# A change to a kernel

A Trainium2 kernel in Tile for eight cores. Each change is traced through the code before it is run; then its result is given, and at the end why.

## The inputs

From the reference program:

~~~python
kernel_name = 'mk_hybrid_d1_jaxref_r8_67a14b'
~~~

The reference program's inputs, by name, type and shape, before any split over the cores:

~~~text
L0_attn_a_x: bfloat16 [2, 2048, 128]
L0_attn_a_norm_w: bfloat16 [128]
L0_attn_a_in_proj_w: bfloat16 [772, 128]
L0_attn_a_conv_w: bfloat16 [256, 4]
L0_attn_a_conv_b: bfloat16 [256]
L0_attn_a_A_log: bfloat16 [4]
L0_attn_a_D: bfloat16 [4]
L0_attn_a_dt_bias: bfloat16 [4]
L0_attn_a_out_proj_w: bfloat16 [128, 256]
L0_attn_b_Wq: bfloat16 [128, 128]
L0_attn_b_Wk: bfloat16 [128, 128]
L0_attn_b_Wv: bfloat16 [128, 128]
L0_attn_b_Wo: bfloat16 [128, 128]
L0_ffn_norm_g: bfloat16 [128]
L0_ffn_norm_b: bfloat16 [128]
L0_ffn_slot_g: bfloat16 [128]
L0_ffn_slot_b: bfloat16 [128]
L0_ffn_scale: bfloat16 [1]
L0_ffn_slot_embeds: bfloat16 [16, 64, 128]
L0_ffn_Wg: bfloat16 [16, 128, 256]
L0_ffn_bg: bfloat16 [16, 256]
L0_ffn_Wu: bfloat16 [16, 128, 256]
L0_ffn_bu: bfloat16 [16, 256]
L0_ffn_Wd: bfloat16 [16, 256, 128]
L0_ffn_bd: bfloat16 [16, 128]
~~~

## The kernel

This version passes the check below. Parts that the changes do not touch are left out, as marked.

~~~python
import numpy as np
import ml_dtypes
from concourse import masks, mybir
import concourse.bass as bass
A = mybir.ActivationFunctionType
O = mybir.AluOpType
AX = mybir.AxisListType
BF = mybir.dt.bfloat16
F32 = mybir.dt.float32
ALL8 = [list(range(8))]
EXPSET = "natural_log_exp_and_others"
NEGBIG = -30000.0
def input_shard_spec():
    e8 = ("core_a", "core_b", "hbm")
    return {
        "L0_attn_a_x": ("core_a", ("core_b", "hbm"), None),
        "L0_ffn_slot_embeds": (e8, None, None),
        "L0_ffn_Wg": (e8, None, None),
        "L0_ffn_bg": (e8, None),
        "L0_ffn_Wu": (e8, None, None),
        "L0_ffn_bu": (e8, None),
        "L0_ffn_Wd": (e8, None, None),
        "L0_ffn_bd": (e8, None),
    }
# ... lines 25 to 35 left out
    off, parts, at = {}, [], 0
# ... lines 37 to 42 left out
def _sels():
    sel = np.zeros((4, 640))
    for i in range(4):
        sel[i, i * 128:(i + 1) * 128] = 1
    sel[0, 512:576] = 1
    sel[1, 576:640] = 1
    return sel.astype(ml_dtypes.bfloat16)
def _table():
    t = np.zeros((8, 36), np.float32)
    for p in range(8):
        q, b = p % 4, p // 4
        if q:
            t[p, p - 1] = 1
        for j in range(4):
            for i in range(4):
                t[p, 8 + j * 4 + i] = 1.0 if j < i < q else 0.0
            t[p, 24 + j] = 0.0 if j < q else NEGBIG
            t[p, 28 + 4 * b + j] = 1.0 if j < q else 0.0
    return t
def kernel(tc, ins, outs):
    nc = tc.nc
    V, S, G, P = nc.vector, nc.scalar, nc.gpsimd, nc.tensor
    out = outs[0]
    I = lambda n: ins["L0_" + n]
# ... lines 67 to 75 left out
    ):
# ... lines 77 to 79 left out
        def T(shape, dt=BF, name=None):
            cnt[0] += 1
            return sb.tile(shape, dt, name=name or f"t{cnt[0]}")
        def PS1(shape, dt=F32):
            cnt[0] += 1
            return pp.tile(shape, dt, name=f"p{cnt[0]}", tag="b1", bufs=nb1[0])
        def PS2(shape, dt=F32):
            cnt[0] += 1
            return pp.tile(shape, dt, name=f"p{cnt[0]}", tag="b2", bufs=2)
        def PSA():
            cnt[0] += 1
            return pp.tile([128, 512], F32, name=f"p{cnt[0]}", tag="acc", bufs=2)
        def PSL(shape, dt=F32):
            cnt[0] += 1
            return pp.tile(shape, dt, name=f"p{cnt[0]}", tag="L", bufs=4)
        mm = lambda o, l, r, s=True, e=True: P.matmul(o, lhsT=l, rhs=r, start=s, stop=e)
        def gather(dst, src, pattern="R p f -> S p R f", a2a=False):
            with tc.collective(replica_groups=ALL8, shared_outs=[dst], sems=1) as cc:
                kw = {"rearrange": pattern} if a2a else {"repeat": pattern}
                inc = cc.remote_dma_broadcast_einops(dst, src, remote_sem=cc.sems[0], **kw)
                cc.wait_inc(cc.sems[0], inc, acquire=[dst])
# ... lines 101 to 104 left out
        cst = T([128, cdata.shape[1]], BF, "cst")
# ... lines 106 to 108 left out
        def col(dst, src, q=nc.sync):
            q.dma_start(out=dst, in_=src)
# ... lines 111 to 118 left out
        cb = T([128, 4], F32, "cb")
        E1, E2 = 1e-5, 1e-6
# ... lines 121 to 124 left out
        ident = idt[:]
        tbl = T([128, 36], F32, "tbl")
        G.dma_start(out=tbl[:], in_=tdram[bass.ds(pid, 1), :].broadcast_to([128, 36]))
# ... lines 128 to 130 left out
        G.dma_start(out=se[:], in_=I("ffn_slot_embeds")[:, :, :].rearrange("e s d -> (e s) d"))
# ... lines 132 to 139 left out
        sels = T([4, 640], BF, "sels")
# ... lines 141 to 143 left out
        wd = T([128, 2, 2, 128], BF, "wd")
# ... lines 145 to 150 left out
        bdr = T([2, 128], BF, "bdr")
# ... lines 152 to 155 left out
        K = {n: cst[:, a:a + w] for n, (a, w) in coff.items()}
        def stats_j(st, mv, xt, j):
            V.bn_stats(st[:, j, :], xt[:, j, :])
            V.bn_aggr(mv[:, j, :], st[:, j, :])
        def stats(xt):
            st = T([128, 4, 6], F32)
            mv = T([128, 4, 2], F32)
            for j in range(4):
                stats_j(st, mv, xt, j)
            return mv
        def rsq(var, n, mult, bias):
            ln = T([128, n], F32)
            r = T([128, n], F32)
            S.activation(ln[:], var, A.Ln, bias=bias, scale=mult)
            S.activation(r[:], ln[:], A.Exp, scale=-0.5)
            return r
        def normed(xt, mv, r):
            xh = T([128, 4, 129], BF)
            G.memset(xh[:, :, 128:129], 1.0)
            nmr = T([128, 4], F32)
            V.scalar_tensor_tensor(nmr[:], mv[:, :, 0], -1.0, r[:], op0=O.mult, op1=O.mult)
            for j in (0, 2):
                V.tensor_scalar(xh[:, j, 0:128], xt[:, j, :], mv[:, j, 0:1], r[:, j:j + 1], op0=O.subtract, op1=O.mult)
            for j in (1, 3):
                S.activation(xh[:, j, 0:128], xt[:, j, :], A.Identity, bias=nmr[:, j:j + 1], scale=r[:, j:j + 1])
            return xh
        def transposed(xh):
            pt = PS1([128, 4, 128], BF)
            for j in range(4):
                P.transpose(pt[:, j, :], xh[:, j, 0:128], ident)
            return pt
        with tc.psum_pool(name="ps1", bufs=1) as pp:
            mv0 = stats(x0)
            r2 = rsq(mv0[:, :, 1], 4, 1.0 + E2, cb[:, 1:2])
            xn = normed(x0, mv0, r2)
            pt = transposed(xn)
            xnT = T([128, 515], BF, "xnT")
            xnt = xnT[:, 3:515]
            hsend = T([128, 4], BF, "hsend")
            V.tensor_copy(hsend[:], pt[:, :, 127])
            V.tensor_copy(xnt.rearrange("p (a b) -> p b a", b=4), pt[:])
            hrec = T([128, 8, 4], BF, "hrec")
            gather(hrec[:], hsend[:])
# ... lines 199 to 201 left out
            nw = nwb[:]
            pd = PS1([128, 4], BF)
            P.transpose(pd[:], wdt[:], ident[0:4, 0:4])
            wdtT = T([128, 4], BF, "wdtT")
            V.tensor_scalar(wdtT[:], pd[:], nw, None, op0=O.mult)
            pw = PS1([128, 512], BF)
            for i, c in enumerate([0, 1, 4, 5]):
                P.transpose(pw[:, 128 * i:128 * i + 128], win[:, c, :], ident)
            wT = T([128, 4, 128], BF, "wT")
            V.tensor_scalar(wT[:].rearrange("p a b -> p (a b)"), pw[:], nw, None, op0=O.mult)
# ... lines 212 to 216 left out
            for c in range(2):
                for k in range(4):
                    V.tensor_scalar(dg[:, c, k, :], ident, cwf[:, c, k:k + 1], None, op0=O.mult)
                    mm(px[:, c, k, :], win[:, 2 + c, :], dg[:, c, k, :])
            for c in range(2):
                S.activation(wx[:, c], px[:, c], A.Copy, scale=nw)
            nA = T([128, 4], F32, "nA")
            S.activation(nA[:], alog[:, 0, :], A.Exp)
            pdt = PS1([128, 4, 4])
            for j in range(4):
                mm(pdt[:, j, :], xnt[:, 128 * j:128 * j + 128], wdtT[:])
            u = T([128, 4, 4], F32)
            V.tensor_tensor(u[:], pdt[:], alog[:, 1, :].unsqueeze(1).broadcast_to([128, 4, 4]), op=O.add)
            ua = T([128, 4, 4], F32)
            S.activation(ua[:], u[:], A.Abs)
            S.activation(ua[:], ua[:], A.Exp, scale=-1.0)
            S.activation(ua[:], ua[:], A.Ln, bias=1.0)
            dt = T([128, 4, 4], F32, "dt")
            V.scalar_tensor_tensor(dt[:], u[:], 0.0, ua[:], op0=O.max, op1=O.add)
            a = T([128, 4, 4], BF, "a")
            V.scalar_tensor_tensor(a[:], dt[:], -1.0, nA[:].unsqueeze(1).broadcast_to([128, 4, 4]), op0=O.mult, op1=O.mult)
            pbt = PS1([128, 4, 128])
            for j in range(4):
                mm(pbt[:, j, :], xnt[:, 128 * j:128 * j + 128], wT[:, 2, :])
            Btok = T([128, 4, 128], BF, "Btok")
            S.copy(Btok[:], pbt[:])
            pb = PS1([128, 512])
            mm(pb[:], wT[:, 2, :], xnt)
            BT = T([128, 512], BF, "BT")
            S.copy(BT[:], pb[:])
            pc = PS1([128, 512])
            mm(pc[:], wT[:, 3, :], xnt)
            CT = T([128, 512], BF, "CT")
            V.tensor_copy(CT[:], pc[:])
            ones = K["tri"][:, 128:256]
            tri = K["tri"][:, 0:128]
            pW = PS1([128, 4, 4, 4])
            mm(pW[:], K["suf"], a[:].unsqueeze(2).broadcast_to([128, 4, 4, 4]), True, False)
            for m in range(1, 4):
                mm(pW[:, 0:m, m:4, :], ones, a[:, m, :].unsqueeze(1).unsqueeze(1).broadcast_to([128, m, 4 - m, 4]), False, m == 3)
            W = T([128, 4, 4, 4], F32, "W")
            S.activation(W[:], pW[:], A.Exp)
            WD = T([128, 4, 4], F32, "WD")
            V.tensor_tensor(WD[:], W[:, :, 3, :], dt[:], op=O.mult)
            pT = PS1([128, 4])
            for j in range(4):
                mm(pT[:], ones, a[:, j, :], j == 0, j == 3)
# ... lines 264 to 266 left out
            hm2 = T([128, 3], F32)
            V.tensor_reduce(hm2[:], hm1[:], axis=AX.X, op=O.add)
            V.tensor_copy(xnT[:, 0:3], hm2[:])
            cvf = T([128, 4], F32, "cvf")
            V.tensor_copy(cvf[:, 0:2], convb[:])
            for hh in range(2):
                V.tensor_copy(cvf[64 * hh:64 * hh + 64, 2:4], alog[64 * hh:64 * hh + 64, 2, hh::2])
            xcT = T([128, 2, 512], BF, "xcT")
            zs = T([128, 2, 512], BF, "zs")
# ... lines 276 to 279 left out
            for c in range(2):
                for i, k in enumerate([3, 2, 1, 0]):
                    mm(pxc[:, c, :], wx[:, c, k, :], xnT[:, k:k + 512], i == 0, i == 3)
                S.activation(xcT[:, c, :], pxc[:, c, :], A.Silu, bias=cvf[:, c:c + 1])
            S.activation(zs[:], pz[:], A.Silu)
            S.preload_act_table_set(EXPSET)
            pxt = PS1([128, 4, 2, 128], BF)
            for c in range(2):
                for j in range(4):
                    P.transpose(pxt[:, j, c, :], xcT[:, c, 128 * j:128 * j + 128], ident)
            pxv = pxt[:].rearrange("p j c (g d) -> p (j c g) d", g=2)
            dxe = T([128, 4, 4, 64], BF, "dxe")
            V.tensor_tensor(dxe[:].rearrange("p j h d -> p (j h) d"), pxv,
                            WD[:].rearrange("p j h -> p (j h)").unsqueeze(2).broadcast_to([128, 16, 64]), op=O.mult)
            pS = PS1([128, 256])
            for j in range(4):
                mm(pS[:], Btok[:, j, :], dxe[:, j].rearrange("p h d -> p (h d)"), j == 0, j == 3)
# ... lines 297 to 309 left out
            for j in range(1, 4):
                G.tensor_tensor(dxl[j - 1][:], dtx[:, 0:j], W[:, 0:j, j - 1, :].unsqueeze(3).broadcast_to([128, j, 4, 64]), op=O.mult)
            pG = PS1([128, 4, 128])
            for j in range(4):
                mm(pG[:, j, :], BT[:, 128 * j:128 * j + 128], CT[:, 128 * j:128 * j + 128])
            Gs = T([128, 4, 128], BF, "Gs")
            V.tensor_copy(Gs[:], pG[:])
            M = T([128, 4, 4, 128], BF, "M")
            py = PS2([128, 2, 512])
            for j in range(4):
                pL = PS1([128, 4, 128])
                mm(pL[:], K["ntri"], a[:, j, :].unsqueeze(2).broadcast_to([128, 4, 128]), True, False)
                mm(pL[:], ident, K["neg"].unsqueeze(1).broadcast_to([128, 4, 128]), False, False)
                for h in range(4):
                    mm(pL[:, h, :], a[:, j, h:h + 1].broadcast_to([128, 128]), tri, False, h == 3)
                Ej = T([128, 4, 128], BF)
                S.activation(Ej[:], pL[:], A.Exp)
# ... lines 327 to 338 left out
            Hl = T([128, 3, 256], BF, "Hl")
            S.copy(Hl[:], pH[:, 0:3, :])
            for j in range(4):
                for h in range(4):
# ... lines 343 to 351 left out
            for c in range(2):
                V.scalar_tensor_tensor(ya[:, c, :], xcT[:, c, :], cvf[:, 2 + c:3 + c], py[:, c, :], op0=O.mult, op1=O.add)
            V.tensor_tensor(ya[:], ya[:], zs[:], op=O.mult)
            pyl = PS2([128, 2, 512])
# ... lines 356 to 360 left out
            V.memset(yb[:, :, 0:128], 0.0)
            po = PS1([128, 2, 128], BF)
            for c in range(2):
                P.transpose(po[:, c, :], wout[:, 128 * c:128 * c + 128], ident)
            woT = T([128, 2, 128], BF, "woT")
            S.copy(woT[:], po[:])
            r1 = rsq(mv0[:, :, 1], 4, 1.0, cb[:, 0:1])
            rp = T([128, 4], F32)
            nm = T([128, 4], F32)
            V.tensor_scalar(rp[:], r1[:], 1.0, None, op0=O.add)
            V.scalar_tensor_tensor(nm[:], mv0[:, :, 0], -1.0, r1[:], op0=O.mult, op1=O.mult)
            xres = T([128, 4, 128], F32, "xres")
            for j in range(4):
                G.tensor_scalar(xres[:, j, :], x0[:, j, :], rp[:, j:j + 1], nm[:, j:j + 1], op0=O.mult, op1=O.add)
            V.tensor_copy(vf[:, 1:6], vec[:, 1:6])
            st = T([128, 6], F32)
            smv = T([128, 2], F32)
            V.bn_stats(st[:], se[:])
            V.bn_aggr(smv[:], st[:])
            sr = rsq(smv[:, 1:2], 1, 1.0, cb[:, 0:1])
            seh = T([128, 128], BF)
            V.tensor_scalar(seh[:], se[:], smv[:, 0:1], sr[:], op0=O.subtract, op1=O.mult)
            pse = PS1([128, 128], BF)
            P.transpose(pse[:], seh[:], ident)
            sgb = T([128, 2], F32)
            V.scalar_tensor_tensor(sgb[:], vf[:, 3:5], -1.0, vf[:, 5:6].broadcast_to([128, 2]), op0=O.mult, op1=O.mult)
            seT1 = T([128, 128], BF, "seT1")
            V.tensor_scalar(seT1[:], pse[:], sgb[:, 0:1], sgb[:, 1:2], op0=O.mult, op1=O.add)
            seT = T([128, 8, 128], BF, "seT")
            gather(seT[:], seT1[:])
# ... lines 391 to 397 left out
            for r_ in range(8):
                G.tensor_scalar(lmask[:, r_, :], ident, tbl[:, 28 + r_:29 + r_], None, op0=O.mult)
            pq = PS1([128, 4, 128], BF)
            for i in range(4):
                P.transpose(pq[:, i, :], wqkvo[:, i, :], ident)
            laT = T([128, 4, 128], BF, "laT")
            V.tensor_copy(laT[:], pq[:])
            Tl = srec[:, bass.ds(bat * 4, 4), 256:264].bitcast(F32)
            wm = T([128, 3, 4, 4], F32)
            V.tensor_tensor(wm[:], Tl.rearrange("p i h -> p h i").unsqueeze(1).broadcast_to([128, 3, 4, 4]),
                            tbl[:, 8:20].rearrange("p (j i) -> p j i", i=4).unsqueeze(2).broadcast_to([128, 3, 4, 4]), op=O.mult)
            wsum = T([128, 3, 4], F32)
            V.tensor_reduce(wsum[:], wm[:], axis=AX.X, op=O.add)
            V.tensor_tensor(wsum[:], wsum[:], tbl[:, 24:27].unsqueeze(2).broadcast_to([128, 3, 4]), op=O.add)
            wx3 = T([128, 3, 4], F32)
            S.activation(wx3[:], wsum[:], A.Exp)
# ... lines 414 to 417 left out
            hwf = hw[:].rearrange("p j h d -> p j (h d)")
            V.tensor_tensor(hin[:], hwf[:, 0, :], hwf[:, 1, :], op=O.add)
            V.tensor_tensor(hin[:], hin[:], hwf[:, 2, :], op=O.add)
            pyc = PS2([128, 2, 512])
            yc = T([128, 2, 512], BF, "yc")
            pO = [PS1([128, 128]) for _ in range(4)]
            str4 = lambda t_, c, j: t_[:, c, :].rearrange("p (a b) -> p b a", b=4)[:, j, :]
            for j in range(4):
                for i, (s_, c) in enumerate((s_, c) for s_ in (ya, yb) for c in range(2)):
                    mm(pO[j][:], str4(s_, c, j), woT[:, c, :], i == 0, False)
            for c in range(2):
                mm(pyc[:, c, :], hin[:, 128 * c:128 * c + 128], CT[:])
                V.tensor_tensor(yc[:, c, :], pyc[:, c, :], Rc[:, c, :], op=O.mult)
            x1 = T([128, 4, 128], F32, "x1")
            for j in range(4):
                for c in range(2):
                    mm(pO[j][:], str4(yc, c, j), woT[:, c, :], False, c == 1)
            st1 = T([128, 4, 6], F32)
            mv1 = T([128, 4, 2], F32)
            for j in range(4):
                V.tensor_tensor(x1[:, j, :], pO[j][:], xres[:, j, :], op=O.add)
                stats_j(st1, mv1, x1, j)
        ALLE = {mybir.EngineType.DVE, mybir.EngineType.PE}
        tri64 = K["tri64"]
        zrow = kvp[0:1, 0, 0:128]
        nat = lambda ap: ap.rearrange("p (a b) -> p b a", b=4)
        def ln_pairs(xin, mv, emit_x, mult, bias, tag, wide=True):
            xh = T([128, 4, 129], BF, tag + "xh")
            if wide:
                G.memset(xh[:, :, 128:129], 1.0)
            nmr = T([128, 4], F32)
            ln = T([128, 4], F32)
            r = T([128, 4], F32)
            pt = PS1([128, 4, 128], BF)
            for q in range(2):
                s = slice(2 * q, 2 * q + 2)
                emit_x(2 * q)
                emit_x(2 * q + 1)
                S.activation(ln[:, s], mv[:, s, 1], A.Ln, bias=bias, scale=mult)
                S.activation(r[:, s], ln[:, s], A.Exp, scale=-0.5)
            for q in range(2):
                s = slice(2 * q, 2 * q + 2)
                V.scalar_tensor_tensor(nmr[:, s], mv[:, s, 0], -1.0, r[:, s], op0=O.mult, op1=O.mult)
                for j in (2 * q, 2 * q + 1):
                    if j % 2 == 0:
                        V.tensor_scalar(xh[:, j, 0:128], xin[:, j, :], mv[:, j, 0:1], r[:, j:j + 1], op0=O.subtract, op1=O.mult)
                    else:
                        S.activation(xh[:, j, 0:128], xin[:, j, :], A.Identity, bias=nmr[:, j:j + 1], scale=r[:, j:j + 1])
                for j in (2 * q, 2 * q + 1):
                    P.transpose(pt[:, j, :], xh[:, j, 0:128], ident)
            return xh, pt
        def ffn(xin, mv, emit_x, tag, last=False):
            xh, pt = ln_pairs(xin, mv, emit_x, 1.0 + E1, cb[:, 2:3], tag)
            xaT = T([128, 512], BF, tag + "xaT")
            for q in range(2):
                V.tensor_scalar(xaT[:, 256 * q:256 * q + 256], pt[:, 2 * q:2 * q + 2, :].rearrange("p b a -> p (b a)"),
                                vf[:, 1:2], vf[:, 2:3], op0=O.mult, op1=O.add)
            snf = T([128, 8, 66], F32, tag + "snd")
            snd = snf[:].bitcast(BF)
            seF = seT[:].rearrange("p a b -> p (a b)")
            Ls, Pms, pTs, PTs, pDs = {}, {}, {}, {}, {}
            def logit(t):
                Ls[t] = PSL([128, 512])
                mm(Ls[t][:], seT[:, t, :], xaT[:])
            def copyPT(t):
                PTs[t] = sb.tile([128, 4, 128], BF, name=f"PT{tag}{t}", tag="PT", bufs=3)
                if t in (2, 5):
                    S.copy(PTs[t][:], pTs[t][:])
                else:
                    V.tensor_copy(PTs[t][:], pTs[t][:])
            def disp(t):
                q, i = t // 2, t % 2
                if i == 0:
                    pDs[q] = PSA()[:, 0:258].rearrange("p (i f) -> p i f", i=2)
                for j in range(4):
                    mm(pDs[q][:, i, :], PTs[t][:, j, :], xh[:, j, :], j == 0, j == 3)
                if i:
                    e = S.copy if q < 3 else V.tensor_copy
                    e(snd[:, 2 * q:2 * q + 2, 0:128], pDs[q][:, :, 0:128])
                    (S.copy if q == 3 else V.tensor_copy)(snf[:, 2 * q:2 * q + 2, 64:65], pDs[q][:, :, 128:129])
            for t in range(4):
                logit(t)
            for s in range(10):
                if s < 8:
                    V.tensor_reduce(snf[:, s, 65:66], Ls[s][:], axis=AX.X, op=O.min)
                    Pms[s] = sb.tile([128, 512], BF, name=f"Pm{tag}{s}", tag="Pm", bufs=3)
                    S.activation(Pms[s][:], Ls[s][:], A.Exp, bias=snf[:, s, 65:66], scale=-1.0)
                if s >= 2:
                    copyPT(s - 2)
                    disp(s - 2)
                if s < 8:
                    pTs[s] = PS1([128, 4, 128], BF)
                    for j in range(4):
                        P.transpose(pTs[s][:, j, :], Pms[s][:, 128 * j:128 * j + 128], ident)
                if s + 4 < 8:
                    logit(s + 4)
            rf = T([128, 8, 66], F32, tag + "rcv")
            gather(rf[:], snf[:], "R p S f -> S p R f", True)
            rcv = rf[:].bitcast(BF)
            den = T([128, 4], F32)
            ngh = T([128, 4, 2], F32)
            ng = T([128, 4], F32)
            dnh = T([128, 4, 2], F32)
            CTk = T([128, 8, 4, 128], BF, tag + "CTk")
            pL, Cm, pC = {}, {}, {}
            def c_logit(j):
                for i in range(2):
                    pL[j, i] = PSL([128, 512])
                    mm(pL[j, i][:], xaT[:, 128 * j:128 * j + 128], seF[:, 512 * i:512 * i + 512])
            def c_max(j):
                for i in range(2):
                    V.tensor_reduce(ngh[:, j, i:i + 1], pL[j, i][:], axis=AX.X, op=O.min)
                V.tensor_tensor(ng[:, j:j + 1], ngh[:, j, 0:1], ngh[:, j, 1:2], op=O.min)
            def c_exp(j):
                Cm[j] = sb.tile([128, 8, 128], BF, name=f"Cm{tag}{j}", tag="Cm", bufs=2)
                for i in range(2):
                    S.activation(Cm[j][:, 4 * i:4 * i + 4, :].rearrange("p a b -> p (a b)"), pL[j, i][:], A.Exp, bias=ng[:, j:j + 1],
                                 scale=-1.0, accum_out=dnh[:, j, i:i + 1])
            def c_tr(j):
                pC[j] = PS1([128, 8, 128], BF)
                for t in range(8):
                    P.transpose(pC[j][:, t, :], Cm[j][:, t, :], ident)
            def c_out(j, e):
                (V.tensor_copy if e is V else S.copy)(CTk[:, :, j, :], pC[j][:])
            c_logit(0)
            c_logit(1)
            c_max(0)
            c_exp(0)
            c_max(1)
            c_tr(0)
            c_out(0, V)
            nM = T([128, 2], F32)
            nmv = rf[:, :, 65].rearrange("p (b r) -> p b r", b=2)
            V.tensor_reduce(nM[:], nmv, axis=AX.X, op=O.min)
            w = T([128, 2, 4], F32)
            V.tensor_tensor(w[:], nM[:].unsqueeze(2).broadcast_to([128, 2, 4]), nmv, op=O.subtract)
            S.activation(w[:], w[:], A.Exp)
            c_exp(1)
            c_logit(2)
            c_logit(3)
            ws = T([128, 2, 4], F32)
            V.tensor_tensor(ws[:], w[:], rf[:, :, 64].rearrange("p (b r) -> p b r", b=2), op=O.mult)
            dn = T([128, 2], F32)
            V.tensor_reduce(dn[:], ws[:], axis=AX.X, op=O.add)
            V.reciprocal(dn[:], dn[:])
            wn = T([128, 2, 4], F32)
            V.tensor_tensor(wn[:], w[:], dn[:].unsqueeze(2).broadcast_to([128, 2, 4]), op=O.mult)
            rw = T([128, 2, 4, 128], BF, tag + "rw")
            pSl = PS1([128, 2, 128])
            for b in range(2):
                V.tensor_tensor(rw[:, b], rcv[:, 4 * b:4 * b + 4, 0:128], wn[:, b].unsqueeze(2).broadcast_to([128, 4, 128]), op=O.mult)
                for r_ in range(4):
                    mm(pSl[:, b, :], rw[:, b, r_, :], ident, r_ == 0, r_ == 3)
            S.preload_act_table_set("gelu_and_others")
            sT = T([128, 2, 2, 64], BF, tag + "sT")
            pg = PSA()[:].rearrange("p (a b) -> p a b", a=4)
            pu = PSA()[:].rearrange("p (a b) -> p a b", a=4)
            mm(pg, bgu[:, 0, :], sels[0:4, 0:512], True, False)
            mm(pu, bgu[:, 1, :], sels[0:4, 0:512], True, False)
            for b in range(2):
                V.tensor_scalar(sT[:, :, b, :], pSl[:, b, :].rearrange("p (e s) -> p e s", e=2), vf[:, 1:2], vf[:, 2:3], op0=O.mult, op1=O.add)
            for p_, w_ in ((pg, wg), (pu, wu)):
                for e in range(2):
                    for f in range(2):
                        mm(p_[:, 2 * e + f, :], w_[:, e, 128 * f:128 * f + 128], sT[:, e].rearrange("p b s -> p (b s)"), False, e + f == 2)
            c_max(2)
            ga = T([128, 4, 128], BF, tag + "ga")
            hh = T([128, 4, 128], BF, tag + "hh")
            pe = PS1([128, 2, 128])
            mm(pe[:], sels[0:2, 512:640], bdr[:].unsqueeze(1).broadcast_to([2, 2, 128]), True, False)
            for e in range(2):
                sl = slice(2 * e, 2 * e + 2)
                S.activation(ga[:, sl, :], pg[:, sl, :], A.Gelu)
                V.tensor_tensor(hh[:, sl, :], ga[:, sl, :], pu[:, sl, :], op=O.mult)
                for b in range(2):
                    for f in range(2):
                        mm(pe[64 * e:64 * e + 64, b, :], hh[:, 2 * e + f, 64 * b:64 * b + 64], wd[:, e, f, :], False, b + f == 2)
            eo = T([128, 2, 4, 128], BF, tag + "eo")
            V.tensor_copy(eo[:, 0], pe[:, 0, :].unsqueeze(1).broadcast_to([128, 4, 128]))
            S.copy(eo[:, 1], pe[:, 1, :].unsqueeze(1).broadcast_to([128, 4, 128]))
            S.preload_act_table_set(EXPSET)
            ea = T([128, 8, 128], BF, tag + "ea")
            gather(ea[:], eo[:].rearrange("p b r d -> p (b r) d"), "R p S f -> S p R f", True)
            c_max(3)
            c_exp(2)
            c_tr(1)
            c_out(1, V)
            c_tr(2)
            c_exp(3)
            c_out(2, V)
            c_tr(3)
            c_out(3, S)
            V.tensor_tensor(den[:], dnh[:, :, 0], dnh[:, :, 1], op=O.add)
            rden = T([128, 4], F32)
            V.reciprocal(rden[:], den[:])
            xo = T([128, 4, 128], BF if last else F32, tag + "xo")
            st = T([128, 4, 6], F32)
            mvo = T([128, 4, 2], F32)
            pX = {}
            def out_x(j):
                pX[j] = PSL([128, 128])
                for t in range(8):
                    mm(pX[j][:], CTk[:, t, j, :], ea[:, t, :], t == 0, t == 7)
                V.scalar_tensor_tensor(xo[:, j, :], pX[j][:], rden[:, j:j + 1], xin[:, j, :], op0=O.mult, op1=O.add)
                if not last:
                    stats_j(st, mvo, xo, j)
                elif j % 2:
                    emit(xo, j // 2)
            return xo, mvo, out_x
        def emit(xo, q):
            fin = T([128, 8, 256], BF, f"fin{q}")
            gather(fin[:], xo[:, 2 * q:2 * q + 2, :].rearrange("p a b -> p (a b)"))
            ov = out.rearrange("b t d -> (b t d)").rearrange("(r p j d) -> p r (j d)", r=8, p=128, j=4)
            for h, q_ in enumerate((nc.sync, nc.scalar)):
                q_.dma_start(out=ov[:, 4 * h:4 * h + 4, 256 * q:256 * q + 256], in_=fin[:, 4 * h:4 * h + 4, :])
        def linattn(xin, mv, emit_x):
            xh, pt = ln_pairs(xin, mv, emit_x, 1.0, cb[:, 0:1], "la", False)
            xT = T([128, 512], BF, "laxT")
            V.tensor_copy(nat(xT[:])[:, 0:2], pt[:, 0:2])
            V.tensor_copy(nat(xT[:])[:, 2:4], pt[:, 2:4])
            pf, ex, rl, ft = {}, {}, {}, {}
            for i in (1, 0):
                pf[i] = PSL([128, 512])
                mm(pf[i][:], laT[:, i, :], xT[:])
            pv = PS1([128, 4, 128])
            for j in range(4):
                mm(pv[:, j, :], xT[:, 128 * j:128 * j + 128], laT[:, 2, :])
            for i in (1, 0):
                rl[i] = T([128, 512], F32)
# ... lines 647 to 649 left out
                ft[i] = T([128, 512], BF)
            kT, qT = ft[1], ft[0]
            V.tensor_copy(va[:, :, :, 0:8], pv[:].rearrange("p j (h e) -> p j h e", h=16))
            V.scalar_tensor_tensor(kT[:], pf[1][:], 0.0, ex[1][:], op0=O.max, op1=O.add)
            vaf = va[:].rearrange("p j h e -> p j (h e)")
            pk = PS1([128, 512], BF)
            for j in range(4):
                P.transpose(pk[:, 128 * j:128 * j + 128], kT[:, 128 * j:128 * j + 128], ident)
            ktok = T([128, 4, 128], BF, "ktok")
            S.copy(ktok[:].rearrange("p a b -> p (a b)"), pk[:])
            V.scalar_tensor_tensor(qT[:], pf[0][:], 0.0, ex[0][:], op0=O.max, op1=O.add)
            bm = K["bmask"]
            pKV = PS1([128, 144])
            for j in range(4):
                mm(pKV[:], ktok[:, j, :], vaf[:, j, :], j == 0, j == 3)
            qe = T([128, 4, 512], BF, "qe")
            for hh in range(3):
                V.tensor_scalar(qe[:, hh, :], qT[:], hmf[:, hh:hh + 1], None, op0=O.mult)
            S.activation(qe[:, 3, :], qT[:], A.Copy, scale=hmf[:, 3:4])
            kvs = T([128, 144], BF, "kvs")
            V.tensor_tensor(kvs[:], pKV[:], bm, op=O.mult)
            kvr = T([128, 8, 144], BF, "kvr")
            gather(kvr[:], kvs[:])
            pN = [PSA() for _ in range(2)]
            no = lambda j: pN[j // 2][:, 144 * (j % 2):144 * (j % 2) + 144]
            At = [T([128, 4, 2, 4, 64], BF, f"At{j}") for j in range(2)]
            for i in range(2):
                mm(pN[i][:, 0:288], zrow, cst[0:1, 0:288], True, False)
            tri8 = tri64.unsqueeze(1).broadcast_to([128, 8, 64])
            def intra_a(q):
                for g in range(4):
                    pA = PSL([128, 2, 4, 64])
                    for b_ in range(2):
                        for c in range(2):
                            lo = 128 * (2 * q + b_) + 64 * c
                            mm(pA[64 * c:64 * c + 64, b_], kT[32 * g:32 * g + 32, lo:lo + 64], qe[32 * g:32 * g + 32, :, lo:lo + 64])
                    pa = pA[:].rearrange("p b h t -> p (b h) t")
                    ag = At[q][:, g].rearrange("p b h t -> p (b h) t")
                    if g % 2 == 0:
                        V.tensor_tensor(ag, pa, tri8, op=O.mult)
                    else:
                        S.copy(ag, pa)
                        G.tensor_tensor(ag, ag, tri8, op=O.mult)
            def intra_b(j):
                for h in range(16):
                    for c in range(2):
                        s = slice(64 * c, 64 * c + 64)
                        mm(no(j)[s, 9 * h:9 * h + 9], At[j // 2][s, h // 4, j % 2, h % 4, :], va[s, j, h, :], False, False)
            def inter(j):
                if j:
                    mm(no(j), qT[:, 128 * j:128 * j + 128], kvp[:, j, :], False, False)
                mm(no(j)[64:128, :], qT[:, 128 * j + 64:128 * j + 128], kvh[:, j, :], False, False)
            intra_a(0)
            pP = PS1([128, 3, 144])
            for j in range(1, 4):
                for jj in range(j):
# ... lines 706 to 708 left out
            for i in range(2):
                pHs.append(PS1([128, 2, 144]))
                for b in range(2):
                    mm(pHs[i][:, b, :], ktok[0:64, 2 * i + b, :], vaf[0:64, 2 * i + b, :])
# ... lines 713 to 719 left out
            for j in range(4):
                inter(j)
            pB = PS1([128, 144])
            for r_ in range(8):
                mm(pB[:], lmask[:, r_, :], kvr[:, r_, :], r_ == 0, r_ == 7)
            kvb = T([128, 144], BF, "kvb")
            V.tensor_copy(kvb[:], pB[:])
            for j in range(4):
                if j == 2:
                    intra_b(2)
                    intra_b(3)
                mm(no(j), qT[:, 128 * j:128 * j + 128], kvb[:], False, j % 2 == 1)
            rd = T([128, 4, 16], F32)
            ot = T([128, 4, 128], BF, "ot")
            oT = T([128, 512], BF, "oT")
            for a_ in range(2):
                nv = pN[a_][:, 0:288].rearrange("p (b h e) -> p b h e", b=2, h=16)
                sl = slice(2 * a_, 2 * a_ + 2)
                V.tensor_scalar(rd[:, sl, :], nv[:, :, :, 8], 1e-8, None, op0=O.add)
                V.reciprocal(rd[:, sl, :], rd[:, sl, :])
                pt2 = PS1([128, 256], BF)
                for b_ in range(2):
                    j = 2 * a_ + b_
                    V.tensor_tensor(ot[:, j, :].rearrange("p (h e) -> p h e", h=16), nv[:, b_, :, 0:8],
                                    rd[:, j, :].unsqueeze(2).broadcast_to([128, 16, 8]), op=O.mult)
                    P.transpose(pt2[:, 128 * b_:128 * b_ + 128], ot[:, j, :], ident)
                S.copy(oT[:, 256 * a_:256 * a_ + 256], pt2[:])
            x3 = T([128, 4, 128], F32, "x3")
            st = T([128, 4, 6], F32)
            mvo = T([128, 4, 2], F32)
            def out_x(j):
                pY = PSL([128, 128])
                mm(pY[:], nat(oT[:])[:, j, :], laT[:, 3, :])
                V.tensor_tensor(x3[:, j, :], pY[:], xin[:, j, :], op=O.add)
                stats_j(st, mvo, x3, j)
            return x3, mvo, out_x
        nb1[0] = 2
        with (
            tc.psum_pool(name="ps2", bufs=1) as pp,
            tc.manual_schedule(engines=ALLE),
        ):
            y = ffn(x1, mv1, lambda j: None, "f1")
            y = linattn(*y)
            _, _, fo = ffn(*y, "f2", last=True)
            for j in range(4):
                fo(j)
~~~

## The check

Each version is built for the chip and then run in the instruction-level simulator with its race detector on. The run must end, and the outputs must be finite and agree with the reference within bounds. A version can fail by a data race, a semaphore race, a deadlock, NaN or inf, wrong values, a read of memory that it has not written, or a refusal by the build. The simulator fills memory that was never written with NaN and refuses most reads of bytes that still belong to an earlier tile. Tile gives a tile its slot at its first write; tiles of one tag take their slots in the order in which the code first writes them, while other ready work may be reordered; a deadlock over slots is found when the kernel is built.

## Change 1, to the kernel above

~~~diff
--- before.py
+++ after.py
@@ -440,8 +440,12 @@
         ALLE = {mybir.EngineType.DVE, mybir.EngineType.PE}
         tri64 = K["tri64"]
         zrow = kvp[0:1, 0, 0:128]
+        def warm(n):
+            for _ in range(n):
+                p = PSL([128, 512])
+                mm(p[:], ident, cst[:, 0:512])
         nat = lambda ap: ap.rearrange("p (a b) -> p b a", b=4)
-        def ln_pairs(xin, mv, emit_x, mult, bias, tag, wide=True):
+        def ln_pairs(xin, mv, emit_x, mult, bias, tag, nwarm, wide=True):
             xh = T([128, 4, 129], BF, tag + "xh")
             if wide:
                 G.memset(xh[:, :, 128:129], 1.0)
@@ -451,10 +455,10 @@
             pt = PS1([128, 4, 128], BF)
             for q in range(2):
                 s = slice(2 * q, 2 * q + 2)
-                emit_x(2 * q)
-                emit_x(2 * q + 1)
+                emit_x(q)
                 S.activation(ln[:, s], mv[:, s, 1], A.Ln, bias=bias, scale=mult)
                 S.activation(r[:, s], ln[:, s], A.Exp, scale=-0.5)
+            warm(nwarm)
             for q in range(2):
                 s = slice(2 * q, 2 * q + 2)
                 V.scalar_tensor_tensor(nmr[:, s], mv[:, s, 0], -1.0, r[:, s], op0=O.mult, op1=O.mult)
@@ -466,8 +470,13 @@
                 for j in (2 * q, 2 * q + 1):
                     P.transpose(pt[:, j, :], xh[:, j, 0:128], ident)
             return xh, pt
+        def stats_pair(st, mv, xt, q):
+            for j in (2 * q, 2 * q + 1):
+                V.bn_stats(st[:, j, :], xt[:, j, :])
+            for j in (2 * q, 2 * q + 1):
+                V.bn_aggr(mv[:, j, :], st[:, j, :])
         def ffn(xin, mv, emit_x, tag, last=False):
-            xh, pt = ln_pairs(xin, mv, emit_x, 1.0 + E1, cb[:, 2:3], tag)
+            xh, pt = ln_pairs(xin, mv, emit_x, 1.0 + E1, cb[:, 2:3], tag, 6)
             xaT = T([128, 512], BF, tag + "xaT")
             for q in range(2):
                 V.tensor_scalar(xaT[:, 256 * q:256 * q + 256], pt[:, 2 * q:2 * q + 2, :].rearrange("p b a -> p (b a)"),
@@ -491,10 +500,10 @@
                     pDs[q] = PSA()[:, 0:258].rearrange("p (i f) -> p i f", i=2)
                 for j in range(4):
                     mm(pDs[q][:, i, :], PTs[t][:, j, :], xh[:, j, :], j == 0, j == 3)
-                if i:
-                    e = S.copy if q < 3 else V.tensor_copy
-                    e(snd[:, 2 * q:2 * q + 2, 0:128], pDs[q][:, :, 0:128])
-                    (S.copy if q == 3 else V.tensor_copy)(snf[:, 2 * q:2 * q + 2, 64:65], pDs[q][:, :, 128:129])
+            def evac(q):
+                e = S.copy if q < 3 else V.tensor_copy
+                e(snd[:, 2 * q:2 * q + 2, 0:128], pDs[q][:, :, 0:128])
+                e(snf[:, 2 * q:2 * q + 2, 64:65], pDs[q][:, :, 128:129])
             for t in range(4):
                 logit(t)
             for s in range(10):
@@ -502,6 +511,8 @@
                     V.tensor_reduce(snf[:, s, 65:66], Ls[s][:], axis=AX.X, op=O.min)
                     Pms[s] = sb.tile([128, 512], BF, name=f"Pm{tag}{s}", tag="Pm", bufs=3)
                     S.activation(Pms[s][:], Ls[s][:], A.Exp, bias=snf[:, s, 65:66], scale=-1.0)
+                if s >= 4 and s % 2 == 0:
+                    evac(s // 2 - 2)
                 if s >= 2:
                     copyPT(s - 2)
                     disp(s - 2)
@@ -511,6 +522,7 @@
                         P.transpose(pTs[s][:, j, :], Pms[s][:, 128 * j:128 * j + 128], ident)
                 if s + 4 < 8:
                     logit(s + 4)
+            evac(3)
             rf = T([128, 8, 66], F32, tag + "rcv")
             gather(rf[:], snf[:], "R p S f -> S p R f", True)
             rcv = rf[:].bitcast(BF)
@@ -543,18 +555,21 @@
             c_logit(1)
             c_max(0)
             c_exp(0)
+            c_logit(2)
             c_max(1)
+            c_exp(1)
             c_tr(0)
-            c_out(0, V)
+            c_max(2)
+            c_logit(3)
+            c_tr(1)
+            warm(0)
             nM = T([128, 2], F32)
             nmv = rf[:, :, 65].rearrange("p (b r) -> p b r", b=2)
             V.tensor_reduce(nM[:], nmv, axis=AX.X, op=O.min)
             w = T([128, 2, 4], F32)
             V.tensor_tensor(w[:], nM[:].unsqueeze(2).broadcast_to([128, 2, 4]), nmv, op=O.subtract)
             S.activation(w[:], w[:], A.Exp)
-            c_exp(1)
-            c_logit(2)
-            c_logit(3)
+            c_exp(2)
             ws = T([128, 2, 4], F32)
             V.tensor_tensor(ws[:], w[:], rf[:, :, 64].rearrange("p (b r) -> p b r", b=2), op=O.mult)
             dn = T([128, 2], F32)
@@ -563,7 +578,7 @@
             wn = T([128, 2, 4], F32)
             V.tensor_tensor(wn[:], w[:], dn[:].unsqueeze(2).broadcast_to([128, 2, 4]), op=O.mult)
             rw = T([128, 2, 4, 128], BF, tag + "rw")
-            pSl = PS1([128, 2, 128])
+            pSl = PSA()[:, 0:256].rearrange("p (b s) -> p b s", b=2)
             for b in range(2):
                 V.tensor_tensor(rw[:, b], rcv[:, 4 * b:4 * b + 4, 0:128], wn[:, b].unsqueeze(2).broadcast_to([128, 4, 128]), op=O.mult)
                 for r_ in range(4):
@@ -571,7 +586,7 @@
             S.preload_act_table_set("gelu_and_others")
             sT = T([128, 2, 2, 64], BF, tag + "sT")
             pg = PSA()[:].rearrange("p (a b) -> p a b", a=4)
-            pu = PSA()[:].rearrange("p (a b) -> p a b", a=4)
+            pu = PSL([128, 512])[:].rearrange("p (a b) -> p a b", a=4)
             mm(pg, bgu[:, 0, :], sels[0:4, 0:512], True, False)
             mm(pu, bgu[:, 1, :], sels[0:4, 0:512], True, False)
             for b in range(2):
@@ -580,49 +595,53 @@
                 for e in range(2):
                     for f in range(2):
                         mm(p_[:, 2 * e + f, :], w_[:, e, 128 * f:128 * f + 128], sT[:, e].rearrange("p b s -> p (b s)"), False, e + f == 2)
-            c_max(2)
+            c_out(0, V)
             ga = T([128, 4, 128], BF, tag + "ga")
             hh = T([128, 4, 128], BF, tag + "hh")
-            pe = PS1([128, 2, 128])
-            mm(pe[:], sels[0:2, 512:640], bdr[:].unsqueeze(1).broadcast_to([2, 2, 128]), True, False)
+            pe = [PS1([128, 128]), PSL([128, 128])]
+            for b in range(2):
+                mm(pe[b][:], sels[0:2, 512:640], bdr[:], True, False)
             for e in range(2):
                 sl = slice(2 * e, 2 * e + 2)
                 S.activation(ga[:, sl, :], pg[:, sl, :], A.Gelu)
                 V.tensor_tensor(hh[:, sl, :], ga[:, sl, :], pu[:, sl, :], op=O.mult)
                 for b in range(2):
                     for f in range(2):
-                        mm(pe[64 * e:64 * e + 64, b, :], hh[:, 2 * e + f, 64 * b:64 * b + 64], wd[:, e, f, :], False, b + f == 2)
+                        mm(pe[b][64 * e:64 * e + 64, :], hh[:, 2 * e + f, 64 * b:64 * b + 64], wd[:, e, f, :], False, f == 1)
             eo = T([128, 2, 4, 128], BF, tag + "eo")
-            V.tensor_copy(eo[:, 0], pe[:, 0, :].unsqueeze(1).broadcast_to([128, 4, 128]))
-            S.copy(eo[:, 1], pe[:, 1, :].unsqueeze(1).broadcast_to([128, 4, 128]))
+            V.tensor_copy(eo[:, 0], pe[0][:].unsqueeze(1).broadcast_to([128, 4, 128]))
+            S.copy(eo[:, 1], pe[1][:].unsqueeze(1).broadcast_to([128, 4, 128]))
             S.preload_act_table_set(EXPSET)
             ea = T([128, 8, 128], BF, tag + "ea")
             gather(ea[:], eo[:].rearrange("p b r d -> p (b r) d"), "R p S f -> S p R f", True)
             c_max(3)
-            c_exp(2)
-            c_tr(1)
+            c_exp(3)
             c_out(1, V)
             c_tr(2)
-            c_exp(3)
             c_out(2, V)
+            rden = T([128, 4], F32)
+            def c_den(s):
+                V.tensor_tensor(den[:, s], dnh[:, s, 0], dnh[:, s, 1], op=O.add)
+                V.reciprocal(rden[:, s], den[:, s])
+            c_den(slice(0, 3))
             c_tr(3)
             c_out(3, S)
-            V.tensor_tensor(den[:], dnh[:, :, 0], dnh[:, :, 1], op=O.add)
-            rden = T([128, 4], F32)
-            V.reciprocal(rden[:], den[:])
             xo = T([128, 4, 128], BF if last else F32, tag + "xo")
             st = T([128, 4, 6], F32)
             mvo = T([128, 4, 2], F32)
             pX = {}
-            def out_x(j):
-                pX[j] = PSL([128, 128])
-                for t in range(8):
-                    mm(pX[j][:], CTk[:, t, j, :], ea[:, t, :], t == 0, t == 7)
-                V.scalar_tensor_tensor(xo[:, j, :], pX[j][:], rden[:, j:j + 1], xin[:, j, :], op0=O.mult, op1=O.add)
-                if not last:
-                    stats_j(st, mvo, xo, j)
-                elif j % 2:
-                    emit(xo, j // 2)
+            def out_x(q):
+                if q:
+                    c_den(slice(3, 4))
+                for j in (2 * q, 2 * q + 1):
+                    pX[j] = PSL([128, 128])
+                    for t in range(8):
+                        mm(pX[j][:], CTk[:, t, j, :], ea[:, t, :], t == 0, t == 7)
+                    V.scalar_tensor_tensor(xo[:, j, :], pX[j][:], rden[:, j:j + 1], xin[:, j, :], op0=O.mult, op1=O.add)
+                if last:
+                    emit(xo, q)
+                else:
+                    stats_pair(st, mvo, xo, q)
             return xo, mvo, out_x
         def emit(xo, q):
             fin = T([128, 8, 256], BF, f"fin{q}")
@@ -631,7 +650,7 @@
             for h, q_ in enumerate((nc.sync, nc.scalar)):
                 q_.dma_start(out=ov[:, 4 * h:4 * h + 4, 256 * q:256 * q + 256], in_=fin[:, 4 * h:4 * h + 4, :])
         def linattn(xin, mv, emit_x):
-            xh, pt = ln_pairs(xin, mv, emit_x, 1.0, cb[:, 0:1], "la", False)
+            xh, pt = ln_pairs(xin, mv, emit_x, 1.0, cb[:, 0:1], "la", 5, False)
             xT = T([128, 512], BF, "laxT")
             V.tensor_copy(nat(xT[:])[:, 0:2], pt[:, 0:2])
             V.tensor_copy(nat(xT[:])[:, 2:4], pt[:, 2:4])
@@ -677,19 +696,20 @@
                 mm(pN[i][:, 0:288], zrow, cst[0:1, 0:288], True, False)
             tri8 = tri64.unsqueeze(1).broadcast_to([128, 8, 64])
             def intra_a(q):
-                for g in range(4):
-                    pA = PSL([128, 2, 4, 64])
-                    for b_ in range(2):
-                        for c in range(2):
-                            lo = 128 * (2 * q + b_) + 64 * c
-                            mm(pA[64 * c:64 * c + 64, b_], kT[32 * g:32 * g + 32, lo:lo + 64], qe[32 * g:32 * g + 32, :, lo:lo + 64])
-                    pa = pA[:].rearrange("p b h t -> p (b h) t")
-                    ag = At[q][:, g].rearrange("p b h t -> p (b h) t")
-                    if g % 2 == 0:
-                        V.tensor_tensor(ag, pa, tri8, op=O.mult)
-                    else:
-                        S.copy(ag, pa)
-                        G.tensor_tensor(ag, ag, tri8, op=O.mult)
+                pA = [PSL([128, 2, 4, 64]) for _ in range(4)]
+                for b_ in range(2):
+                    for c in range(2):
+                        lo = 128 * (2 * q + b_) + 64 * c
+                        for g in range(4):
+                            mm(pA[g][64 * c:64 * c + 64, b_], kT[32 * g:32 * g + 32, lo:lo + 64], qe[32 * g:32 * g + 32, :, lo:lo + 64])
+                pa = [p_[:].rearrange("p b h t -> p (b h) t") for p_ in pA]
+                ag = [At[q][:, g].rearrange("p b h t -> p (b h) t") for g in range(4)]
+                for g in (1, 2, 3):
+                    S.copy(ag[g], pa[g])
+                G.tensor_tensor(ag[1], ag[1], tri8, op=O.mult)
+                V.tensor_tensor(ag[0], pa[0], tri8, op=O.mult)
+                for g in (2, 3):
+                    V.tensor_tensor(ag[g], ag[g], tri8, op=O.mult)
             def intra_b(j):
                 for h in range(16):
                     for c in range(2):
@@ -747,11 +767,12 @@
             x3 = T([128, 4, 128], F32, "x3")
             st = T([128, 4, 6], F32)
             mvo = T([128, 4, 2], F32)
-            def out_x(j):
-                pY = PSL([128, 128])
-                mm(pY[:], nat(oT[:])[:, j, :], laT[:, 3, :])
-                V.tensor_tensor(x3[:, j, :], pY[:], xin[:, j, :], op=O.add)
-                stats_j(st, mvo, x3, j)
+            def out_x(q):
+                for j in (2 * q, 2 * q + 1):
+                    pY = PSL([128, 128])
+                    mm(pY[:], nat(oT[:])[:, j, :], laT[:, 3, :])
+                    V.tensor_tensor(x3[:, j, :], pY[:], xin[:, j, :], op=O.add)
+                stats_pair(st, mvo, x3, q)
             return x3, mvo, out_x
         nb1[0] = 2
         with (
@@ -761,5 +782,5 @@
             y = ffn(x1, mv1, lambda j: None, "f1")
             y = linattn(*y)
             _, _, fo = ffn(*y, "f2", last=True)
-            for j in range(4):
-                fo(j)
+            for q in range(2):
+                fo(q)
~~~

### Trace

1. Hunks in order.
- `warm(n)`: n tiles of tag L, each written by one matmul and never read.
- `ln_pairs`: new `nwarm`, `emit_x(q)` once per pair.
- `stats_pair`: `bn_stats` on two j, then `bn_aggr` on two.
- `disp`/`evac`: the `pDs` copies (tag acc) move later; the count column uses `e`.
- c_ phase: `c_logit(2)`, `c_exp(1)`, `c_max(2)`, `c_logit(3)`, `c_tr(1)`, `c_exp(2)` move earlier; `c_out(0)` and `c_out(1)` move later.
- `pSl` goes from b1 to acc, `pu` from acc to L; `pe` splits into one b1 and one L tile.
- `c_den` splits `den`/`rden` into columns 0:3 and 3:4.
- `out_x(q)` takes pairs in both bodies.
- `intra_a` opens four L tiles and loops g innermost.
- The tail is `for q in range(2): fo(q)`.

2. `warm`. `mm(p[:], ident, cst[:, 0:512])` needs 512 columns of `cst`. The printed uses of `K` name `tri` (256), `suf`, `ntri` and `neg` (128 each, as their operands require), so at least 640. Output is [128,512] fp32, 2048 bytes, one bank. `_consts` is partly left out; the values are used as matmul operands by the passing code. Can six tiles on four slots stall? Each has only its PE writer, so each frees when that matmul ends. The last four hand over to `logit(0..3)`, also PE. No reader waits on them.

3. `emit_x(q)`. In f1 it is `lambda j: None`. In linattn it is the ffn `out_x`: `emit_x(0)` does j=0,1 and writes `mvo[:, 0:2]`; the `A.Ln` on `mv[:, s, 1]` with s=0:2 follows. `emit_x(1)` does j=2,3 before s=2:4. `stats_pair` writes each `st[:, j]` before its `bn_aggr`. The positional call `"la", 5, False` binds nwarm=5, wide=False. In f2 the last output uses `fo(0)`, `fo(1)`, emitting `xo[:, 2q:2q+2]` after both j. All four rows are covered.

4. `evac`. Guard: `s >= 4 and s % 2 == 0`, argument `s // 2 - 2`.
- s=2: disp(0) opens pDs[0]; s=3: disp(1) fills i=1; s=4: evac(0), then disp(2) opens pDs[1].
- s=6: evac(1), then disp(4) opens pDs[2], which needs pDs[0]'s slot, freed by evac(0).
- s=8: evac(2), with t=4,5 done at s=6,7; disp(6) opens pDs[3] in pDs[1]'s slot.
- s=9: disp(7); after the loop evac(3).

Every q is evacuated once, before `gather(rf[:], snf[:], ...)`. Columns 64 and 65 of `snf` and the bf16 columns 0:128 (words 0:64) do not overlap. ScalarE may read PSUM and write fp32 SBUF.

5. L slots in the c phase; PE and DVE keep code order under `manual_schedule`.
- c_logit(0), c_logit(1) take four banks.
- c_logit(2) needs the pL[0] pair: freed by c_max(0) and c_exp(0), both earlier, with no need of c_logit(2).
- c_logit(3) needs the pL[1] pair: freed by c_max(1) and c_exp(1). On PE, c_tr(0) stands between and needs only c_exp(0).
- `pu` and `pe[1]` need two more: the pL[2] pair is freed by `c_max(2)` and `c_exp(2)`.

Does `c_exp(2)` itself wait on something behind `pu`? It needs a Cm slot of two: Cm[0]'s, freed by c_tr(0), already earlier on PE. No cycle. c_exp(3) takes Cm[1]'s, freed by c_tr(1).

6. b1, two slots: pC[0], pC[1], pe[0], pC[2], pC[3]. pe[0] needs pC[0] copied: `c_out(0, V)` stands after the `sT` writes on DVE. Those need `pSl`, whose matmuls precede pe on PE. So DVE reaches c_out(0) without pe. pC[2] needs `c_out(1, V)` or the `eo[:, 0]` copy, both earlier on DVE. `c_out(3, S)` is not held to PE order by a later tile. Closed: the old `pSl` no longer asks for a third b1 slot.

7. acc: `pSl` needs pDs[2] or pDs[3] freed, by evac(2), evac(3); `pg` takes the other. Both drain before linattn's two `pN`. `PSA()[:, 0:256]` rearranged is [128,2,128]; `sT` reads `pSl[:, b, :]` as before. The b=1 start clears bits in the bank, but b=0's four-term sum is complete by then.

8. `pe`. `mm(pe[b][:], sels[0:2, 512:640], bdr[:], True, False)` contracts 2 rows, giving [128,128], and sets bits on all quadrants of that bank. Then rows 64e:64e+64 add f=0,1 with no start. Might the second bias start wipe the first? No: the Trainium skill's PSUM page confines a start's clear to one bank, and pe[0], pe[1] are distinct live tiles. Stop at f==1 ends each half. `hh` reads `ga` from SBUF and `pu` from PSUM, one PSUM input.

9. `c_den(slice(0, 3))` reads `dnh` columns 0..2, written by c_exp(0), (1), (2), all earlier. Column 3 comes with `if q: c_den(slice(3, 4))` before `rden[:, 3:4]` is used at q=1; q=0 uses columns 0 and 1. `c_exp(3)` is coded before both. No unwritten read.

10. `intra_a`. Four L tiles at once; the earlier `pf[1]`, `pf[0]` have been consumed by the `kT`, `qT` writes. Lines 647 to 649, which make `ex`, are left out. First writes come at b_=0, c=0 in order g=0..3. Could different row tiles now strike one bank together? `pA[g]` gets only rows 32g:32g+32, so each bank has a single row tile; the TensorE hazard on the PSUM page concerns one shared bank. Four (b_, c) writes fill partitions 0:64 and 64:128 at b_=0,1: all 2048 bytes before any read.

11. Masking: ag[1] by G, ag[0] by V directly from PSUM, ag[2], ag[3] by V after `S.copy(ag[g], pa[g])`. All four get `tri8` once. The G instruction touches SBUF only. The lines that call `intra_a(1)` are left out; a second batch needs the four banks freed by these S copies and one V op, none of which needs a later PE instruction.

12. Output L tiles: four `pX`, then `warm(5)` in the next `ln_pairs`. Warm waits on DVE's `scalar_tensor_tensor`, which precedes in DVE order and depends on pX only. CTk for j=3 waits on `c_out(3, S)`, fed by c_tr(3) earlier on PE. The `pY` pairs behave alike.

13. Table sets: `c_exp(2)` is now coded before the gelu preload and c_exp(3) after the EXPSET preload. The Trainium skill's ScalarE page says a compiler back-end pass places a load before each activation that needs one, so this concerns speed.

14. Weighing: no certain fault appeared. The riskiest new access is `pu`/`pe[1]` in tag L, closed by `c_exp(2)` standing ahead of them with its Cm slot freed by c_tr(0). The residue is the unseen linattn lines. The forecast is a pass.

Verdict before the run: it passes the check (chance of passing: 86 in 100).

### Result

The version passed the check.

## Why change 1 passed

A near version deadlocked:

~~~text
concourse.bass_interp.DeadlockException: Deadlock detected!
Tile p186_840 (needed by I-842, InstMatmult from kernel.py::95) is waiting for a slot of tag 'b1' of pool 'ps2' (bufs=2); all of that tag's slots are held by p176_799, p179_815.
If the tiles on a line above must be live at the same time, raise bufs= for their tag or give some of them another tag.
Core 0, ins I-843, InstMatmult from kernel.py::95 deadlocked waiting for instruction I-842, InstMatmult from kernel.py::95 to start in instruction I-843
Core 0, ins I-844, InstMatmult from kernel.py::95 deadlocked waiting for instruction I-843, InstMatmult from kernel.py::95 to start in instruction I-844
~~~

From that version to this one:

~~~diff
--- before.py
+++ after.py
@@ -579,5 +579,5 @@
             V.tensor_tensor(wn[:], w[:], dn[:].unsqueeze(2).broadcast_to([128, 2, 4]), op=O.mult)
             rw = T([128, 2, 4, 128], BF, tag + "rw")
-            pSl = PS1([128, 2, 128])
+            pSl = PSA()[:, 0:256].rearrange("p (b s) -> p b s", b=2)
             for b in range(2):
                 V.tensor_tensor(rw[:, b], rcv[:, 4 * b:4 * b + 4, 0:128], wn[:, b].unsqueeze(2).broadcast_to([128, 4, 128]), op=O.mult)
@@ -587,5 +587,5 @@
             sT = T([128, 2, 2, 64], BF, tag + "sT")
             pg = PSA()[:].rearrange("p (a b) -> p a b", a=4)
-            pu = PSA()[:].rearrange("p (a b) -> p a b", a=4)
+            pu = PSL([128, 512])[:].rearrange("p (a b) -> p a b", a=4)
             mm(pg, bgu[:, 0, :], sels[0:4, 0:512], True, False)
             mm(pu, bgu[:, 1, :], sels[0:4, 0:512], True, False)
@@ -599,5 +599,5 @@
             ga = T([128, 4, 128], BF, tag + "ga")
             hh = T([128, 4, 128], BF, tag + "hh")
-            pe = [PSL([128, 128]) for _ in range(2)]
+            pe = [PS1([128, 128]), PSL([128, 128])]
             for b in range(2):
                 mm(pe[b][:], sels[0:2, 512:640], bdr[:], True, False)
~~~

The place most easily broken is the b1 tag, which has two slots under `nb1[0] = 2`. The change writes `c_tr(0)` and `c_tr(1)` before the combine, so pC[0] and pC[1] hold both slots. Their copies come late: `c_out(0, V)` stands after the `sT` writes on DVE, and those read `pSl`.

The line that keeps this right is `pSl = PSA()[:, 0:256].rearrange(...)`. It takes `pSl` from the acc tag, where `evac(2)` and `evac(3)` free the slots. DVE can then reach `c_out(0, V)`, and pe[0] follows in the freed b1 slot.

The near version had `pSl = PS1([128, 2, 128])`. Its message names tile p186 waiting for b1, held by p176 and p179. Counting names gives c_tr(0) as p176, the c_logit(3) pair as p177 and p178, and c_tr(1) as p179. Then nM, w, ws, dn, wn and rw are p180 to p185, so p186 is `pSl`.

The slot it needs waits on `c_out(0, V)`, which waits in DVE's code order under `manual_schedule` behind `sT`, and `sT` waits for `pSl`. The rule (slots of a tag, kept order of DVE and PE) comes from the code and the message. The near fault is a build-time deadlock, so nothing reaches a chip.

The trace in hindsight. The forecast was right. Step 6 decided it: it names pC[0] and pC[1] as b1 holders, puts `c_out(0, V)` behind `sT`, and ends that "the old `pSl` no longer asks for a third b1 slot". That is the near version's fault.

Step 1 is false in saying that `c_out(1)` moves later: its line is unchanged in the diff, still after the second gather and `c_max(3)`, and `c_tr(1)` moves away from it.

Step 5 is false in "needs only c_exp(0)": c_tr(0) also needs a b1 slot held by pTs[6] or pTs[7], freed by copyPT at s=8 or s=9, earlier in code.

Step 12 is false in "depends on pX only": the operation also reads `rden` and `xin`, both ready earlier on DVE.

Step 14 ranks `pu`/`pe[1]` above `pSl`, the placement the near run shows to matter. Steps 2, 10 and 11 touched left-out lines; the pass settles those doubts for the build and the simulator.

To carry over. When transposes move ahead of a block while their PSUM copies stand behind it, count the slots of that tag held across the block, and check that no tile the block needs shares the tag while all of its slots are held, when engine order is kept as coded.
